# A change to a kernel

A Trainium2 kernel in raw Bass. Each change is traced through the code before it is run; then its result is given, and at the end why.

## The inputs

From the reference program:

~~~python
kernel_name = 'mk_conv_preact_d2_conv_nchw512_r2_ba38c7'
~~~

The reference program's inputs, by name, type and shape:

~~~text
x: float32 [4, 256, 32, 32]
L0_conv_ln_w: float32 [256]
L0_conv_ln_b: float32 [256]
L0_conv_q_w: float32 [256, 256]
L0_conv_k_w: float32 [256, 256]
L0_conv_v_w: float32 [256, 256]
L0_conv_o_w: float32 [256, 256]
L0_conv_W1: float32 [8, 32, 32]
L0_conv_b1: float32 [8, 1, 32]
L0_conv_ttt_ln_w: float32 [8, 32]
L0_conv_ttt_ln_b: float32 [8, 32]
L0_conv_lr_w: float32 [8, 1, 256]
L0_conv_lr_b: float32 [8, 1, 1]
L0_conv_tok_idx_delta: float32 [16]
L0_conv_post_w: float32 [256]
L0_conv_post_b: float32 [256]
L1_conv_W: float32 [256, 281]
L1_conv_bias: float32 [256]
~~~

## The kernel

This version passes the check below. Parts that the changes do not touch are left out, as marked.

~~~python
from contextlib import ExitStack
import numpy as np
import concourse.bass as bass
from concourse import mybir
F32 = mybir.dt.float32
ALU = mybir.AluOpType
ACT = mybir.ActivationFunctionType
AX = mybir.AxisListType
ds = bass.ds
P = 128
B, C, H, W_ = 4, 256, 32, 32
N = H * W_
NT = B * N
J = C // P
NH, HD, CS = 8, 32, 16
NC = N // CS
E = 2
BLK = 512
NBLK = NT // BLK
PER = N // BLK
GROUP = 8
KS = 5
S = KS * KS
PAD = KS // 2
RB = 4
NRB = H // RB
XW = W_ + 2 * PAD
# ... lines 28 to 40 left out
def build(nc, x, out, wq, wk, wv, wo, wlr, wx, ws, params, consts, rope):
    ctx = ExitStack()
    with ctx:
        def sb(name, shape):
            return ctx.enter_context(nc.sbuf_tensor(name, shape, F32))
        def sem(name):
            return ctx.enter_context(nc.semaphore(name))
        X = sb("X", [P, J, NT])
        KP = sb("KP", [P, J, NT])
        QP = sb("QP", [P, J, NT])
        TK = sb("TK", [P, J, 2, NT])
        TT, KN = TK[:, :, 0, :], TK[:, :, 1, :]
# ... lines 53 to 57 left out
        def pcol(name, i=0, n=1, rows=P):
            at = PARAM_AT[name][0] + i
            return par[0:rows, at:at + n]
# ... lines 61 to 65 left out
        gn_a, gn_c = scol(B * J), scol(B * J)
# ... lines 67 to 101 left out
        PS = ctx.enter_context(nc.psum_tensor("PS", [P, 8, BLK], F32))
# ... lines 103 to 105 left out
        pick = sb("pick", [P, 4, P])
        def ccol(name, i=0, n=None, rows=P):
            at, w = CONST_AT[name]
            n = w - i if n is None else n
            return cst[0:rows, at + i:at + i + n]
        ident, mean_c, mean_g = ccol("ident"), ccol("mean_c"), ccol("mean_g")
        def group_norm(block, src, tag, extra_vector=None, extra_loads=None, have_stats=False):
            s_bn, s_mv, s_g1, s_gc, s_dev, s_g2, s_var, s_sd, s_r, s_a = (
                sem(f"{tag}_{n}") for n in ("bn", "mv", "g1", "gc", "dev", "g2", "var", "sd", "r", "a"))
            s_in = [sem(f"{tag}_in{b}") for b in range(B)]
            s_par = sem(f"{tag}_par")
# ... lines 117 to 122 left out
            def _(dve):
                for b in range(0 if have_stats else B):
                    for j in range(J):
                        if extra_loads:
                            dve.wait_ge(s_in[b], 16)
                        for h in range(PER):
                            nc.vector.bn_stats(
                                st[:, b, h, j, :],
                                src[:, j, b * N + h * BLK:b * N + (h + 1) * BLK]).then_inc(s_bn, 1)
# ... lines 132 to 145 left out
                nc.vector.tensor_tensor(gdev, gdev, gdev, ALU.mult).then_inc(s_dev, 1)
                dve.wait_ge(s_g2, 1)
                nc.vector.tensor_tensor(gdev, PS[:, 1, 0:B * J], g2[:, :, 1], ALU.add).then_inc(s_var, 1)
                dve.wait_ge(s_sd, 1)
                nc.vector.reciprocal(gn_a, gn_a).then_inc(s_r, 1)
                dve.wait_ge(s_r, 1)
                nc.vector.scalar_tensor_tensor(gn_c, g2[:, :, 0], -1.0, gn_a, ALU.mult, ALU.mult
# ... lines 153 to 162 left out
            def _(act):
# ... lines 164 to 167 left out
                nc.scalar.activation(gn_a, gdev, ACT.Sqrt, bias=eps5).then_inc(s_sd, 1)
        xv = x.rearrange("b (j p) n -> p j b n", p=P)
        carve = Carve()
        cosT, sinT = carve(N), carve(N)
        sq = carve(J, BLK)
        sd = carve(P)
# ... lines 174 to 179 left out
        s_k0 = sem("s_k0")
        s_pick = sem("pick_rows")
        s_wl0 = sem("wl_zero")
        s_w, s_rt, s_sp2 = sem("s_w"), sem("ropetab"), sem("spread_table")
        FIRST = CONST_AT["spread"][0]
        def first_loads(sp, s_in, s_par):
            sp.dma_start(X[:, :, 0:N], xv[:, :, 0, :]).then_inc(s_in[0], 16)
            sp.dma_start(par[:, :], params).then_inc(s_par, 16)
            sp.dma_start(cst[:, 0:FIRST], consts[:, 0:FIRST]).then_inc(s_par, 16)
            for b in range(1, B):
                sp.dma_start(X[:, :, b * N:(b + 1) * N], xv[:, :, b, :]).then_inc(s_in[b], 16)
# ... lines 191 to 198 left out
        with nc.Block() as block:
            s_d = sem("derive")
            def derive(dve, s_par):
# ... lines 202 to 207 left out
                nc.vector.tensor_scalar(neg_g, pcol("g", 0, E), -1.0, None, ALU.mult).then_inc(s_d, 1)
                nc.vector.tensor_tensor(bbg, pcol("bb", 0, E), pcol("g", 0, E), ALU.mult).then_inc(s_d, 1)
                nc.vector.tensor_tensor(g2row, pcol("g_row", 0, HD), pcol("g_row", 0, HD), ALU.mult
                                        ).then_inc(s_d, 1)
                n[0] = 3
                link(nc.vector.tensor_tensor(tok, ccol("inv_t"), pcol("delta", 0, CS), ALU.add))
                link(nc.vector.tensor_scalar(tok, tok, 0.0, None, ALU.max))
                link(nc.vector.tensor_tensor(
                    amask.rearrange("p (e t) -> p e t", e=E),
                    ccol("causal").rearrange("p (e t) -> p e t", e=E),
                    tok.unsqueeze(1).broadcast_to([P, E, CS]), ALU.mult))
                link(nc.vector.tensor_scalar(amask, amask, -1.0, None, ALU.mult))
                link(nc.vector.tensor_scalar(upd_mask, ccol("emask"), tok[:, CS - 1:CS], -1.0,
                                             ALU.mult, ALU.mult))
                link(nc.vector.tensor_scalar(ones_blk[:, :], ccol("chunk_ones"), tok[:, CS - 1:CS], -1.0,
                                             ALU.mult, ALU.mult))
                w1 = pcol("w1", 0, J * HD).rearrange("p (j d) -> p j d", d=HD)
                link(nc.vector.tensor_reduce(gdev[:, 0:J], w1, AX.X, ALU.add))
                link(nc.vector.tensor_reduce(gdev[:, J:J + 1], pcol("b1_row", 0, HD), AX.X, ALU.add))
                link(nc.vector.scalar_tensor_tensor(
                    w0.rearrange("p (j d) -> p j d", d=HD),
                    gdev[:, 0:J].unsqueeze(2).broadcast_to([P, J, HD]), -1.0 / HD, w1, ALU.mult, ALU.add))
                link(nc.vector.scalar_tensor_tensor(
                    b0, gdev[:, J:J + 1].broadcast_to([P, HD]), -1.0 / HD, pcol("b1_row", 0, HD),
                    ALU.mult, ALU.add))
            @block.gpsimd
            def _(pool):
# ... lines 235 to 238 left out
                pool.memset(pick[:, :, :], 0.0).then_inc(s_pick, 1)
                pool.wait_ge(s_pick, 1)
                for g in range(4):
                    pool.memset(pick[HD * g:HD * g + 1, g, :], 1.0).then_inc(s_pick, 1)
# ... lines 243 to 248 left out
        def layer_norm(tag, src, sq, sd, eps, w, b, scale, spread_bank, ready=None, sums=None, at=None):
            q = {n: sem(f"{tag}_{n}") for n in ("in", "mean", "xc", "sq", "var", "sd", "rs", "wide", "xh", "xn", "add",
                                               "addsq")}
            def tile(i, j):
                return src[:, j, ds((i if at is None else at[i]) * BLK, BLK)]
            def act_a(act, i):
                for j in range(J):
                    scale(act, i, j).then_inc(q["in"], 1)
            def pool_sum(pool, i, first):
                mean, there = value(pool, i + 0), value(pool, i * J + J)
                pool.wait_ge(s_k0, 2)
                pool.wait_ge(q["in"], there)
                if not first:
                    pool.wait_ge(q["mean"], mean)
                nc.gpsimd.tensor_tensor(sums[0], tile(i, 0), tile(i, 1), ALU.add).then_inc(q["add"], 1)
            def pool_sum_squares(pool, i, first):
                var, there = value(pool, i + 0), value(pool, i * J + J)
                pool.wait_ge(s_k0, 2)
                pool.wait_ge(q["sq"], there)
                if not first:
                    pool.wait_ge(q["var"], var)
                nc.gpsimd.tensor_tensor(sums[1], sq[:, 0, :], sq[:, 1, :], ALU.add).then_inc(q["addsq"], 1)
            def pe_mean(pe, i, first):
                if not first:
                    pe.wait_ge(q["xc"], i * J)
                if sums:
                    pe.wait_ge(q["add"], i + 1)
                    nc.tensor.matmul(PS[:, 0, :], mean_c, sums[0], start=True, stop=True
                                     ).then_inc(q["mean"], 1)
                    return
                pe.wait_ge(ready or q["in"], i * J + J)
                for j in range(J):
                    m = nc.tensor.matmul(PS[:, 0, :], mean_c, tile(i, j), start=(j == 0), stop=(j == J - 1))
                m.then_inc(q["mean"], 1)
            def dve_center(dve, i):
                dve.wait_ge(q["mean"], i + 1)
                for j in range(J):
                    nc.vector.tensor_tensor(tile(i, j), tile(i, j), PS[:, 0, :], ALU.subtract
                                            ).then_inc(q["xc"], 1)
            def act_square(act, i, first):
                if not first:
                    act.wait_ge(q["addsq" if sums else "var"], i + 0)
                for j in range(J):
                    act.wait_ge(s_k0, 2)
                    act.wait_ge(q["xc"], i * J + j + 1)
                    nc.scalar.activation(sq[:, j, :], tile(i, j), ACT.Square).then_inc(q["sq"], 1)
            def pe_var(pe, i, first):
                if not first:
                    pe.wait_ge(q["xh"], i * J)
                if sums:
                    pe.wait_ge(q["addsq"], i + 1)
                else:
                    pe.wait_ge(q["sq"], i * J + J)
                parts = (sums[1],) if sums else (sq[:, 0, :], sq[:, 1, :])
                for k, v in enumerate(parts):
                    for g in range(4):
                        m = nc.tensor.matmul(PS[HD * g:HD * g + HD, 1, 0:P], mean_c[:, 0:HD],
                                             v[:, g * P:(g + 1) * P], start=(k == 0),
                                             stop=(k == len(parts) - 1), skip_group_check=True)
                m.then_inc(q["var"], 1)
            def act_sd(act, i, first):
                act.wait_ge(q["var"], i + 1)
                if not first:
                    act.wait_ge(q["wide"], i + 0)
                nc.scalar.activation(sd, PS[:, 1, 0:P], ACT.Sqrt, bias=eps).then_inc(q["sd"], 1)
            def dve_invert(dve, i):
                dve.wait_ge(q["sd"], i + 1)
                nc.vector.reciprocal(sd, sd).then_inc(q["rs"], 1)
            def pe_widen(pe, i, first):
                if first:
                    pe.wait_ge(s_pick, 5)
                pe.wait_ge(q["rs"], i + 1)
# ... lines 321 to 334 stand in the diff
                    act.wait_ge(q["xh"], i * J + j + 1)
                    nc.scalar.activation(tile(i, j), tile(i, j), ACT.Identity, scale=pcol(w, j),
                                         bias=pcol(b, j)).then_inc(q["xn"], 1)
            return q, tile, act_a, pe_mean, dve_center, act_square, pe_var, act_sd, dve_invert, pe_widen, dve_scale, \
                act_affine, pool_sum, pool_sum_squares
        ga8 = sb("ga8", [P, 2, J, NBLK])
        def spread_gn(dve, s):
            for k, src in enumerate((gn_a, gn_c)):
                for j in range(J):
                    nc.vector.tensor_copy(
                        ga8[:, k, j, :].rearrange("p (b h) -> p b h", h=PER),
                        src.rearrange("p (b j) -> p b j", j=J)[:, :, j].unsqueeze(2).broadcast_to([P, B, PER])
                    ).then_inc(s, 1)
        s_sp, s_qperm = sem("gn_spread"), sem("qperm")
        with nc.Block() as block:
            q1, xt, act_a, pe_mean, dve_center, act_square, pe_var, act_sd, dve_invert, pe_widen, dve_scale, \
                act_affine, pool_sum, pool_sum_squares = \
                layer_norm("ln1", X, sq, sd, eps5, "ln_w", "ln_b",
                           lambda act, i, j: nc.scalar.activation(
                               X[:, j, ds(i * BLK, BLK)], X[:, j, ds(i * BLK, BLK)], ACT.Identity,
                               scale=ga8[:, 0, j, ds(i, 1)], bias=ga8[:, 1, j, ds(i, 1)]),
                           1, sums=(sum_x, sum_sq))
            s_proj, s_kc, s_ksw, s_ksin, s_rope, s_tt, s_lr, s_kperm, s_ttf, s_tr, s_sig, s_spread, s_lrh = (
                sem(n) for n in ("proj", "kc", "ksw", "ksin", "rope", "tt", "lr", "kperm", "ttf", "lr_tr", "sig",
                                 "lr_spread", "lr_h"))
            NPJ = 7
            def rate_rows(i):
                if isinstance(i, int) and i == 0:
                    return lrt[:, 0:P]
                return X[:, 0, ds((i - 1) * BLK, P)]
            @block.sync
            def _(sp):
                def permute(i, first):
                    if not first:
                        sp.wait_ge(s_kperm, i * 128)
                    sp.wait_ge(s_rope, i * 2 * J + J)
                    for k in range(J):
                        for a2 in range(2):
                            for e in range(E):
                                a = 2 * k + a2
                                r = 2 * HD * a2 + HD * e
                                sp.dma_start(KN[HD * a:HD * a + HD, e, ds(i * BLK, BLK)],
                                             KP[r:r + HD, k, ds(i * BLK, BLK)]).then_inc(s_kperm, 16)
                permute(0, True)
                with sp.Fori(1, NBLK) as i:
                    permute(i, False)
                sp.wait_ge(s_kperm, NBLK * 128)
                sp.wait_ge(s_sp2, 16)
            @block.tensor
            def _(pe):
                pe.wait_ge(s_w, 64)
                def proj(i, m, first):
                    if m < 2 * J:
                        lhs = lambda j: wkv[:, j, m * P:(m + 1) * P]
                    else:
                        lhs = lambda j: wvw[:, j, (m - 2 * J) * P:(m - 2 * J + 1) * P]
                    if not first:
                        if m < 2 * J:
                            pe.wait_ge(s_ksw, (i - 1) * (2 * J) + m + 1)
                        else:
                            pe.wait_ge(s_tt, (i - 1) * J + m - 2 * J + 1)
                        if m == 0:
                            pe.wait_ge(s_lr, i + 0)
                    for j in range(J):
                        mm = nc.tensor.matmul(PS[:, 2 + m, :], lhs(j), xt(i, j), start=(j == 0), stop=(j == J - 1))
                    mm.then_inc(s_proj, 1)
                def rates(i):
                    pe.wait_ge(s_ksw, value(pe, i * (2 * J) + 1))
                    for j in range(J):
                        for g in range(4):
                            mm = nc.tensor.matmul(PS[HD * g:HD * g + HD, 2, 0:P], wl[:, j, :],
                                                  xt(i, j)[:, g * P:(g + 1) * P], start=(j == 0),
                                                  stop=(j == J - 1), skip_group_check=True)
# ... lines 408 to 429 left out
                pe.wait_ge(q1["xh"], NBLK * J)
# ... lines 431 to 446 left out
            def _(dve):
                def rope_in(i, m, first):
# ... lines 449 to 453 left out
                    nc.vector.tensor_tensor(kc[:, t, :], PS[:, 2 + m, :], cosT[:, h], ALU.mult).then_inc(s_kc, 1)
                    nc.vector.stream_shuffle(ksw[:, t, :], PS[:, 2 + m, :], swap).then_inc(s_ksw, 1)
                def finish_target(i):
                    dve.wait_ge(s_kperm, i * 128 + 128)
                    for j in range(J):
                        dve.wait_ge(s_tt, i * J + j + 1)
                        nc.vector.scalar_tensor_tensor(TT[:, j, ds(i * BLK, BLK)], KN[:, j, ds(i * BLK, BLK)],
                                                       pcol("g", j), TT[:, j, ds(i * BLK, BLK)],
                                                       ALU.mult, ALU.add).then_inc(s_ttf, 1)
# ... lines 463 to 494 left out
            def _(pool):
                def rope_out(i, m):
# ... lines 497 to 502 left out
                    nc.gpsimd.tensor_tensor(ksw[:, t, :], ksw[:, t, :], sinT[:, h], ALU.mult).then_inc(s_ksin, 1)
                    pool.wait_ge(s_rt, 32)
                    pool.wait_ge(s_ksin, done)
                    nc.gpsimd.tensor_tensor(dst, ksw[:, t, :], kc[:, t, :], ALU.add).then_inc(s_rope, 1)
# ... lines 507 to 524 left out
            def _(act):
                def v_out(i, j):
                    act.wait_ge(s_proj, i * NPJ + 2 * J + j + 2)
                    nc.scalar.activation(TT[:, j, ds(i * BLK, BLK)], PS[:, 2 + 2 * J + j, :], ACT.Identity,
                                         scale=neg_g[:, j:j + 1], bias=bbg[:, j:j + 1]).then_inc(s_tt, 1)
# ... lines 530 to 587 left out
        sq, sd = carve(J, BLK), carve(P)
        spare = KP[:, :, :].rearrange("p j n -> p (j n)")[:, 3 * J * (H + 2 * PAD) * W_:]
        wxt = spare[:, 0:J * C].rearrange("p (j c) -> p j c", j=J)
        wsw = spare[:, J * C:J * C + C]
        s_w2 = sem("w2")
        s_pre, s_wo, s_o, s_oc, s_x1, s_st2 = (sem(n) for n in ("pre", "wo", "o", "oc", "x1", "stats2"))
        ORDER = [i * PER + h for h in range(PER) for i in range(B)]
        s_xr = [sem(f"xr{b}") for b in range(B)]
        def gain(act, i, j):
            return nc.scalar.activation(blk_of(TT[:, j, :], ORDER[i]), blk_of(TT[:, j, :], ORDER[i]), ACT.Identity,
                                        scale=pcol("g", j), bias=pcol("bb", j))
        q2, ot, act_a, pe_mean, dve_center, act_square, pe_var, act_sd, dve_invert, pe_widen, \
            dve_scale, act_affine, _, _ = \
            layer_norm("ln2", TT, sq, sd, eps6, "post_w", "post_b", gain,
                       4, ready=s_pre, at=ORDER)
        with nc.Block() as block:
            names = ("init wcopy bcopy kt2 qt2 qr kr tkh khx base qbase corr s1 am z p sq ss sz zc v sd r ts y yp m u u2 "
                     "yl c w yc gl upd attn zq sqq ssq sdq rq zn zt ot").split()
            q = {n: sem(f"scan_{n}") for n in names}
# ... lines 607 to 623 left out
            def _(pe):
                for k in range(J):
                    nc.tensor.matmul(PS[:, WB + k, 0:B * HD].rearrange("p (b d) -> p b d", b=B), ident,
                                     w0[:, k * HD:(k + 1) * HD].unsqueeze(1).broadcast_to([P, B, HD]),
                                     start=True, stop=True, skip_group_check=True)
                nc.tensor.matmul(PS[:, BB, 0:B * HD].rearrange("p (b d) -> p b d", b=B), ident,
                                 b0.unsqueeze(1).broadcast_to([P, B, HD]), start=True, stop=True,
                                 skip_group_check=True).then_inc(q["init"], 1)
                def base(n, p, ready, state):
# ... lines 633 to 637 left out
                    for b in range(B):
                        for k in range(J):
                            for a2 in range(2):
                                r, a = 2 * HD * a2, 2 * k + a2
                                mm = nc.tensor.matmul(
# ... lines 643 to 645 left out
                                    skip_group_check=True)
                    mm.then_inc(q["base"], 1)
                def grads(width, bank, p, part):
                    for b in range(B):
                        for a in range(4):
                            mm = nc.tensor.matmul(PS[HD * a:HD * a + HD, bank, b * width:b * width + HD],
# ... lines 652 to 654 left out
                                                  start=False, stop=True, skip_group_check=True)
                    return mm
                def update(p):
                    for b in range(B):
                        for a in range(4):
                            k, a2 = divmod(a, 2)
                            nc.tensor.matmul(PS[2 * HD * a2:2 * HD * a2 + 2 * HD, WB + k, b * HD:b * HD + HD],
                                             KHX[p][HD * a:HD * a + HD, b, :, :].rearrange("p e d -> p (e d)"),
                                             GL[p][HD * a:HD * a + HD, b, :],
                                             start=False, stop=True, skip_group_check=True)
                    for a in range(4):
                        rows = slice(HD * a, HD * a + HD)
                        mm = nc.tensor.matmul(PS[rows, BB, 0:B * HD], ones_blk[rows, rows],
                                              GL[p][rows, :, :].rearrange("p b d -> p (b d)"),
                                              start=False, stop=True, skip_group_check=True)
                    mm.then_inc(q["upd"], 1)
                def body(c, p):
# ... lines 672 to 694 left out
                    for b in range(B):
                        for k in range(J):
                            for a2 in range(2):
                                r, a = 2 * HD * a2, 2 * k + a2
                                mm = nc.tensor.matmul(
# ... lines 700 to 702 left out
                                    skip_group_check=True)
# ... lines 704 to 732 left out
            def _(dve):
# ... lines 734 to 740 left out
                def out_rows(c, p):
# ... lines 742 to 744 left out
                    nc.vector.tensor_tensor(ZQ[p], PS[:, QB[p], 0:B * HD].rearrange("p (b d) -> p b d", b=B),
                                            Bs[p], ALU.add).then_inc(q["zq"], 1)
                def out_var(c):
                    dve.wait_ge(q["sqq"], c + 1)
                    nc.vector.tensor_reduce(ssq, SQQ, AX.X, ALU.add).then_inc(q["ssq"], 1)
# ... lines 750 to 757 left out
                def body(c, p):
# ... lines 759 to 764 left out
                    nc.vector.tensor_tensor(Z1, zb, Bs[1 - p] if past(c, 1) else Bs[0], ALU.add
                                            ).then_inc(q["z"], 1)
                    dve.wait_ge(q["z"], c + 1)
                    nc.vector.tensor_tensor(PZ, Z1, g2row.unsqueeze(1).broadcast_to([P, B, HD]), ALU.mult
                                            ).then_inc(q["p"], 1)
                    nc.vector.tensor_reduce(sz, Z1, AX.X, ALU.add).then_inc(q["sz"], 1)
                    dve.wait_ge(q["sq"], c + 1)
                    nc.vector.tensor_reduce(ss, SQ, AX.X, ALU.add).then_inc(q["ss"], 1)
                    dve.wait_ge(q["sz"], c + 1)
                    nc.vector.scalar_tensor_tensor(ZC, bc(sz), -1.0 / HD, Z1, ALU.mult, ALU.add
# ... lines 775 to 779 left out
                    dve.wait_ge(q["sd"], c + 1)
                    dve.wait_ge(q["tkh"], c + 1)
                    nc.vector.tensor_tensor(TS, TKH[p][:, 0, :, :], bc(sd1), ALU.mult).then_inc(q["ts"], 1)
# ... lines 783 to 790 left out
                    nc.vector.tensor_tensor(YY[:, 0, :, :], PZ, TS, ALU.add).then_inc(q["y"], 1)
                    dve.wait_ge(q["y"], c + 1)
                    dve.wait_ge(q["zc"], c + 1)
                    nc.vector.tensor_tensor(YY[:, 1, :, :], YY[:, 0, :, :], ZC, ALU.mult).then_inc(q["yp"], 1)
                    dve.wait_ge(q["yp"], c + 1)
                    nc.vector.tensor_reduce(sums, YY.rearrange("p s b d -> p (s b) d"), AX.X, ALU.add
# ... lines 797 to 799 left out
                    nc.vector.scalar_tensor_tensor(
                        cc.rearrange("p s b -> p (s b)"), sums, -1.0 / HD,
                        lead.rearrange("p s b -> p (s b)"), ALU.mult, ALU.mult).then_inc(q["c"], 1)
                    dve.wait_ge(q["c"], c + 1)
                    nc.vector.tensor_tensor(WX, ZC, bc(cc[:, 1, :]), ALU.mult).then_inc(q["w"], 1)
                    dve.wait_ge(q["yl"], c + 1)
                    nc.vector.tensor_tensor(YC, YL, bc(cc[:, 0, :]), ALU.add).then_inc(q["yc"], 1)
                    dve.wait_ge(q["w"], c + 1)
                    dve.wait_ge(q["yc"], c + 1)
                    nc.vector.tensor_tensor(GL[p], WX, YC, ALU.add).then_inc(q["gl"], 1)
# ... lines 810 to 834 left out
                def statistics(i):
                    for m in range(J):
                        dve.wait_ge(s_x1, i * J + m + 1)
                        nc.vector.bn_stats(
                            stat.rearrange("p (k s) -> p k s", s=6)[:, ORDER[i] * J + m, :],
                            blk_of(KN[:, m, :], ORDER[i])).then_inc(s_st2, 1)
# ... lines 841 to 853 left out
            def _(pool):
                def blocks(c, p):
                    if past(c, 2):
                        pool.wait_ge(q["base"], c - 1)
                    nc.gpsimd.tensor_tensor(
                        KT2[p], chunk(KP, c).unsqueeze(2).broadcast_to([P, J * B, E, CS]),
                        ccol("emask_k").unsqueeze(1).unsqueeze(3).broadcast_to([P, J * B, E, CS]),
                        ALU.mult).then_inc(q["kt2"], 1)
# ... lines 862 to 866 left out
                def masks(c, p):
# ... lines 868 to 870 left out
                    nc.gpsimd.tensor_tensor(
                        AM[p].rearrange("p b s e t -> p (b s) e t"),
                        S1[p].unsqueeze(2).broadcast_to([P, 2 * B, E, CS]),
                        mask2.rearrange("p (k e t) -> p k e t", e=E, t=CS), ALU.mult).then_inc(q["am"], 1)
                def out_norm(c, p):
                    if past(c, 1):
                        pool.wait_ge(q["zt"], c + 0)
                    nc.gpsimd.tensor_tensor(ZN, ZQ[p], bc(sdq[1 - p]), ALU.mult).then_inc(q["zn"], 1)
                def body(c, p):
# ... lines 880 to 883 left out
                    nc.gpsimd.tensor_tensor(lead[:, 0, :], var1[p], lrh[:, ds(c, 1), :].squeeze(1), ALU.mult
                                            ).then_inc(q["u"], 1)
                    pool.wait_ge(q["u"], c + 1)
                    nc.gpsimd.tensor_tensor(lead[:, 1, :], var1[p], lead[:, 0, :], ALU.mult).then_inc(q["u2"], 1)
                    pool.wait_ge(q["y"], c + 1)
                    nc.gpsimd.tensor_tensor(YL, YY[:, 0, :, :], bc(lead[:, 0, :]), ALU.mult).then_inc(q["yl"], 1)
# ... lines 890 to 902 left out
                def pre(i):
                    for j in range(J):
                        pool.wait_ge(q2["in"], i * J + j + 1)
                        pool.wait_ge(s_qperm, 16 * 2 * J * E)
                        nc.gpsimd.tensor_tensor(blk_of(TT[:, j, :], ORDER[i]), blk_of(TT[:, j, :], ORDER[i]),
                                                blk_of(X[:, j, :], ORDER[i]), ALU.add).then_inc(s_pre, 1)
                def residual(i):
                    pool.wait_ge(s_xr[ORDER[i] // PER], 16)
                    for m in range(J):
                        pool.wait_ge(s_oc, i * J + m + 1)
                        nc.gpsimd.tensor_tensor(blk_of(KN[:, m, :], ORDER[i]), blk_of(X[:, m, :], ORDER[i]),
                                                blk_of(KN[:, m, :], ORDER[i]), ALU.add).then_inc(s_x1, 1)
# ... lines 915 to 929 left out
            def _(act):
# ... lines 931 to 938 left out
                def khx(c, p):
                    act.wait_ge(q["tkh"], c + 1)
                    for e in range(E):
                        kx = nc.scalar.activation(KHX[p][:, :, e, :], TKH[p][:, 1, :, :], ACT.Copy,
                                                  scale=upd_mask[:, e:e + 1])
# ... lines 944 to 949 left out
                def qt2(c, p):
                    if past(c, 2):
                        act.wait_ge(q["qbase"], c - 1)
                    for e in range(E):
                        a = nc.scalar.activation(QT2[p][:, :, e, :], chunk(QP, c), ACT.Copy,
                                                 scale=ccol("emask_k", e, 1))
# ... lines 956 to 965 left out
                def out_sd(c, p):
# ... lines 967 to 969 left out
                    nc.scalar.activation(sdq[1 - p], ssq, ACT.Sqrt, bias=eps6, scale=1.0 / HD).then_inc(q["sdq"], 1)
# ... lines 971 to 975 left out
                def body(c, p):
# ... lines 977 to 979 left out
                    nc.scalar.activation(sd1, ss, ACT.Sqrt, bias=eps6, scale=1.0 / HD).then_inc(q["sd"], 1)
                    if past(c, 1):
                        act.wait_ge(q["u2"], c + 0)
                    nc.scalar.activation(var1[p], ss, ACT.Identity, bias=eps6, scale=1.0 / HD).then_inc(q["v"], 1)
# ... lines 984 to 1029 left out
                act_square(act, 0, True)
                out_store(NC - 4)
                out_sd(NC - 2, 0)
                out_square(NC - 1, 1)
                out_store(NC - 3)
                out_sd(NC - 1, 1)
                act_sd(act, 0, True)
                out_store(NC - 2)
                act_square(act, 1, False)
                act_affine(act, 0)
                out_store(NC - 1)
                act.wait_ge(q["ot"], NC)
                for i in range(NBLK):
                    follow(i)
                output(NBLK - 1)
            @block.sync
            def _(sp):
                for k in range(J):
                    for a2 in range(2):
                        for e in range(E):
                            a = 2 * k + a2
                            r = 2 * HD * a2 + HD * e
                            sp.dma_start(X[HD * a:HD * a + HD, e, :], QP[r:r + HD, k, :]).then_inc(s_qperm, 16)
                sp.dma_start(wsm[:, :, :], wo).then_inc(s_wo, 16)
                sp.wait_ge(s_qperm, 16 * 2 * J * E)
                sp.wait_ge(q["tkh"], NC)
                for b in range(B):
                    sp.dma_start(KN[:, :, b * N:(b + 1) * N], xv[:, :, b, :]).then_inc(s_xr[b], 16)
                sp.wait_ge(q["qbase"], NC)
                sp.dma_start(wxt, wx).then_inc(s_w2, 16)
                sp.dma_start(wsw[0:S, :], ws).then_inc(s_w2, 16)
        with nc.Block() as block:
            group_norm(block, KN, "gn2", have_stats=True)
        flat = lambda t: t[:, :, :].rearrange("p j n -> p (j n)")
        NXP = J * XW * W_
        XP = [flat(KP)[:, s * NXP:(s + 1) * NXP].rearrange("p (j r x) -> p j r x", j=J, x=W_)
              for s in range(3)]
        NG = NRB * KS * XW
        GW = KS * W_
        G = flat(QP)[:, 0:NG]
        STAGES = [(NRB * KS, XW, 16, 20), (NRB * KS, 20, 8, 12), (NRB * KS, 12, 4, 8),
                  (NRB * KS, 8, 2, 6), (NRB * KS, 6, 1, KS)]
        FIRST_BIT = 2
        carve = Carve()
        DST, SRC = [], [G.rearrange("p (r w) -> p r w", w=XW)]
        at = [flat(QP), NG]
        for k, (r, w, _, kept) in enumerate(STAGES):
            n = r * kept
            if at[1] + n > J * NT:
                at = [TT[:, 0, :], 0]
            DST.append(at[0][:, at[1]:at[1] + n].rearrange("p (r w) -> p r w", w=kept))
            if k + 1 < len(STAGES):
                SRC.append(at[0][:, at[1]:at[1] + n].rearrange("p (r w) -> p r w", w=STAGES[k + 1][1]))
            at[1] += n
        TMP = [flat(X)[:, k * 2048:k * 2048 + r * kept].rearrange("p (r w) -> p r w", w=kept)
               for k, (r, w, _, kept) in zip((0, 1, 2, 0, 1), STAGES)]
        YB = [TT[:, 1, s * 2048:(s + 1) * 2048].rearrange("p (k n) -> p k n", k=PER * J)
              for s in range(2)]
        DN = carve(NRB, S)
        DSQ = carve(NRB, S)
        nrm = carve(NRB)
        DT = carve(N)
        ov = out.rearrange("b (j p) n -> p j b n", p=P)
        with nc.Block() as block:
            (s_pad, s_xg, s_gram, s_gs, s_tmp, s_st, s_dsq, s_dss, s_dsd, s_dr, s_dn, s_dt, s_dtc,
             s_conv, s_relu, s_y) = (
                sem(n) for n in ("pad", "xg", "gram", "gs", "btmp", "bstage", "dsq", "dss", "dsd", "dr",
                                 "dn", "dt", "dtc", "conv", "relu", "yfin"))
# ... lines 1098 to 1103 stand in the diff
            def _(sp):
                def store(b, p, h):
                    if b == B - 1 and h == PER - 1:
                        sp.wait_ge(s_ylast, 1)
                        sp.wait_ge(s_y, b * CV + (h + 1) * J - 1)
                    else:
                        sp.wait_ge(s_y, b * CV + (h + 1) * J)
                    for o in range(J):
                        sp.dma_start(ov[:, o, ds(b, 1), h * BLK:(h + 1) * BLK].rearrange("p b n -> p (b n)"),
                                     YB[p][:, h * J + o, :]).then_inc(s_out[p], 16)
                for b in range(B):
                    for h in range(PER):
                        store(b, b % 2, h)
                for p in range(2):
                    sp.wait_ge(s_out[p], 16 * CV * B // 2)
            @block.gpsimd
            def _(pool):
                for p in range(3):
                    nc.gpsimd.memset(XP[p][:, :, 0:PAD, :], 0.0)
                    nc.gpsimd.memset(XP[p][:, :, XW - PAD:XW, :], 0.0)
                g3 = G.rearrange("p (r x) -> p r x", x=XW)
                nc.gpsimd.memset(g3[:, :, 0:PAD], 0.0)
                nc.gpsimd.memset(g3[:, :, XW - PAD:XW], 0.0).then_inc(s_pad, 1)
                def fin(b, p, k):
                    h, o = divmod(k, J)
                    pool.wait_ge(s_relu, b * CV + k + 1)
                    nc.gpsimd.tensor_tensor(YB[p][:, k, :], YB[p][:, k, :],
                                            KN[:, o, ds(b * N + h * BLK, BLK)], ALU.add).then_inc(s_y, 1)
                for b in range(B):
                    for k in range(CV - (b == B - 1)):
                        fin(b, b % 2, k)
            @block.tensor
            def _(pe):
# ... lines 1137 to 1143 stand in the diff
                        for rb in (2 * g, 2 * g + 1):
                            for j in range(J):
                                for r in range(RB):
                                    row = RB * rb + r
                                    mm = nc.tensor.matmul(
                                        PS[W_ * r:W_ * r + W_, g % 2, (rb % 2) * GW:(rb % 2 + 1) * GW],
                                        XP[b % 3][:, j, PAD + row, :],
                                        XP[b % 3][:, j, row:row + KS, :].rearrange("p r x -> p (r x)"),
                                        start=(j == 0), stop=(j == J - 1), skip_group_check=True)
                        mm.then_inc(s_gram, 1)
                def conv(b, k):
                    h, o = divmod(k, J)
                    if b:
                        pe.wait_ge(s_relu, (b - 1) * CV + k + 1)
                    for j in range(J):
                        nc.tensor.matmul(PS[:, CB[k], :], wxt[:, j, o * P:(o + 1) * P],
                                         XP[b % 3][:, j, PAD + 16 * h:PAD + 16 * h + 16, :].rearrange(
                                             "p r x -> p (r x)"), start=(j == 0), stop=False)
                def turn(b):
                    pe.wait_ge(s_dn, b + 1)
                    if b:
                        pe.wait_ge(s_dtc, b * 2)
                    for rb in range(NRB):
                        tr = nc.tensor.transpose(PS[0:S, 4 + rb // 4, (rb % 4) * P:(rb % 4 + 1) * P],
                                                 DN[:, rb, :], ident)
                        if rb % 4 == 3:
                            tr.then_inc(s_dt, 1)
                def described(b, k):
                    h, o = divmod(k, J)
                    pe.wait_ge(s_dtc, b * 2 + h + 1)
                    nc.tensor.matmul(PS[:, CB[k], :], wsw[0:S, o * P:(o + 1) * P],
                                     DT[0:S, h * BLK:(h + 1) * BLK], start=False, stop=True
                                     ).then_inc(s_conv, 1)
                gram(0)
                for b in range(B):
                    if b + 1 < B:
                        gram(b + 1)
                    conv(b, 0)
                    conv(b, 1)
                    turn(b)
                    conv(b, 2)
                    described(b, 0)
                    described(b, 1)
                    conv(b, 3)
                    described(b, 2)
                    described(b, 3)
            @block.vector
            def _(dve):
                def body(b, first):
                    for k, (r, w, sh, kept) in enumerate(STAGES):
                        if k == 0:
                            dve.wait_ge(s_gs, b * (NRB // 2) + NRB // 2)
                        else:
                            dve.wait_ge(s_st, b * NS + k)
                        nc.vector.tensor_scalar(TMP[k], SRC[k][:, :, sh:sh + kept], ccol("shift_on", FIRST_BIT + k, 1), None,
                                                ALU.mult).then_inc(s_tmp, 1)
                        dve.wait_ge(s_tmp, b * NS + k + 1)
                        nc.vector.scalar_tensor_tensor(DST[k], SRC[k][:, :, 0:kept], ccol("shift_off", FIRST_BIT + k, 1),
                                                       TMP[k], ALU.mult, ALU.add).then_inc(s_st, 1)
                    dve.wait_ge(s_st, b * NS + NS)
                    D = DST[-1].rearrange("p (a r) w -> p a (r w)", r=KS)
                    nc.vector.tensor_tensor(DSQ, D, D, ALU.mult).then_inc(s_dsq, 1)
                    dve.wait_ge(s_dsq, b + 1)
                    nc.vector.tensor_reduce(nrm, DSQ, AX.X, ALU.add).then_inc(s_dss, 1)
                    dve.wait_ge(s_dsd, b + 1)
                    nc.vector.reciprocal(nrm, nrm).then_inc(s_dr, 1)
                    dve.wait_ge(s_dr, b + 1)
                    if not first:
# ... lines 1212 to 1217 stand in the diff
                k = CV - 1
                dve.wait_ge(s_relu, B * CV)
                nc.vector.tensor_tensor(YB[1][:, k, :], YB[1][:, k, :], KN[:, J - 1, NT - BLK:NT], ALU.add
# ... lines 1221 to 1230 stand in the diff
                            bias=gn_c[:, b * J + j:b * J + j + 1]).then_inc(s_xg, 1)
                def evacuate(b):
                    if b:
                        act.wait_ge(s_st, (b - 1) * NS + 1)
                    for g in range(NRB // 2):
                        act.wait_ge(s_gram, b * (NRB // 2) + g + 1)
                        nc.scalar.activation(
                            G.rearrange("p (a r x) -> p a r x", a=NRB, x=XW)[:, 2 * g:2 * g + 2, :, PAD:PAD + W_]
                            .rearrange("p a r x -> p (a r) x"),
                            PS[:, g % 2, 0:2 * GW].rearrange("p (r x) -> p r x", x=W_), ACT.Copy
                        ).then_inc(s_gs, 1)
                def norm(b):
                    act.wait_ge(s_dss, b + 1)
                    nc.scalar.activation(nrm, nrm, ACT.Sqrt, bias=eps6).then_inc(s_dsd, 1)
                def descriptor(b):
                    if b:
                        act.wait_ge(s_conv, b * CV)
                    for h in range(2):
                        act.wait_ge(s_dt, b * 2 + h + 1)
                        nc.scalar.activation(DT[0:S, h * BLK:(h + 1) * BLK], PS[0:S, 4 + h, :], ACT.Copy
                                             ).then_inc(s_dtc, 1)
                def relu(b):
                    p = b % 2
                    if b >= 2:
                        act.wait_ge(s_out[p], (b // 2) * 16 * CV)
                    for k in range(CV):
                        h, o = divmod(k, J)
# ... lines 1258 to 1264 stand in the diff
                for b in range(B):
                    if b + 1 < B:
                        evacuate(b + 1)
                    norm(b)
                    if 3 <= b + 2 < B:
                        scale(b + 2)
                    descriptor(b)
                    relu(b)
def constants():
    p = np.arange(P)
    row_e, row_t = (p // CS) % E, p % CS
    c = {}
    c["ident"] = np.eye(P)
    c["mean_c"] = np.full((P, P), 1.0 / C)
    c["mean_g"] = (p[:, None] // GROUP == p[None, :] // GROUP) / GROUP
    c["chunk_ones"] = p[:, None] // CS == p[None, :] // CS
    c["emask"] = row_e[:, None] == np.arange(E)
    c["emask_k"] = ((p // HD) % E)[:, None] == np.arange(E)
    col_e, col_t = np.divmod(np.arange(E * CS), CS)
    c["causal"] = (row_e[:, None] == col_e) & (row_t[:, None] <= col_t)
    c["inv_t"] = np.broadcast_to((1.0 / np.arange(1, CS + 1, dtype=np.float32)), (P, CS))
    r, xx = np.divmod(p, W_)
    bits = np.stack([(r >> 1) & 1, r & 1] + [(xx >> k) & 1 for k in (4, 3, 2, 1, 0)], 1)
    c["shift_on"], c["shift_off"] = bits, 1 - bits
    c["spread"] = np.concatenate([(p[:, None] == n * CS + col_t[None, :]) * (col_e == e) / HD
                                  for n in range(8) for e in range(E)], 1)
    table = np.concatenate([np.asarray(c[k], np.float32).reshape(P, w) for k, w in CONST.items()], 1)
    inv = (1.0 / 10000.0 ** (np.arange(0, HD, 2, dtype=np.float32) / np.float32(HD))).astype(np.float32)
    angle = np.arange(N, dtype=np.float32)[None, :] * inv[:, None]
    cos, sin = np.cos(angle), np.sin(angle)
    rope = np.stack([np.tile(np.concatenate([cos, cos]), (P // HD, 1)),
                     np.tile(np.concatenate([-sin, sin]), (P // HD, 1))], 1)
    return np.ascontiguousarray(table), np.ascontiguousarray(rope.astype(np.float32))
def kernel(x, L0_conv_ln_w, L0_conv_ln_b, L0_conv_q_w, L0_conv_k_w, L0_conv_v_w, L0_conv_o_w, L0_conv_W1,
           L0_conv_b1, L0_conv_ttt_ln_w, L0_conv_ttt_ln_b, L0_conv_lr_w, L0_conv_lr_b,
           L0_conv_tok_idx_delta, L0_conv_post_w, L0_conv_post_b, L1_conv_W, L1_conv_bias):
    import concourse.bacc as bacc
    from concourse.bass_utils import run_bass_kernel_spmd
    a = np.asarray
    paired = [4 * e + 2 * k + a2 for k in range(J) for a2 in range(2) for e in range(E)]
    rows = [4 * e + g for g in range(4) for e in range(E)]
    def stationary(w):
        return np.ascontiguousarray(a(w).T.reshape(J, P, -1).transpose(1, 0, 2))
    def by_head(w):
        return a(w).reshape(NH, HD, C)[paired].reshape(C, C)
    def channels(v):
        return a(v).reshape(J, P).T
    pars = dict(
        ln_w=channels(L0_conv_ln_w), ln_b=channels(L0_conv_ln_b), post_w=channels(L0_conv_post_w),
        post_b=channels(L0_conv_post_b), conv_b=channels(L1_conv_bias),
        g=channels(a(L0_conv_ttt_ln_w).reshape(C)), bb=channels(a(L0_conv_ttt_ln_b).reshape(C)),
        g_row=np.repeat(a(L0_conv_ttt_ln_w)[rows], CS, 0),
        b1_row=np.repeat(a(L0_conv_b1).reshape(NH, HD)[rows], CS, 0),
        delta=np.tile(a(L0_conv_tok_idx_delta)[None], (P, 1)),
        lr_b=np.tile(a(L0_conv_lr_b).reshape(NH, 1), (P // NH, 1)),
        w1=a(L0_conv_W1)[paired].reshape(J, P, HD).transpose(1, 0, 2).reshape(P, J * HD),
    )
    table, rope = constants()
    arrays = dict(
        x=np.ascontiguousarray(a(x).reshape(B, C, N)),
        wq=stationary(by_head(L0_conv_q_w)), wk=stationary(by_head(L0_conv_k_w)),
        wv=stationary(L0_conv_v_w), wo=stationary(L0_conv_o_w),
        wlr=stationary(a(L0_conv_lr_w).reshape(NH, C)),
        wx=stationary(a(L1_conv_W)[:, :C]), ws=np.ascontiguousarray(a(L1_conv_W)[:, C:].T),
        params=np.ascontiguousarray(np.concatenate([pars[k] for k in PARAM], 1)),
        consts=table, rope=rope)
    nc = bacc.Bacc("TRN2", target_bir_lowering=False, num_devices=1)
    order = ["x", "wq", "wk", "wv", "wo", "wlr", "wx", "ws", "params", "consts", "rope"]
    aps = {k: nc.dram_tensor(f"in_{k}", arrays[k].shape, F32, kind="ExternalInput").ap() for k in order}
    o = nc.dram_tensor("out_0", (B, C, N), F32, kind="ExternalOutput").ap()
# ... lines 1335 to 1337 left out
    return r.results[0]["out_0"].reshape(B, C, H, W_)
~~~

## The check

Each version is built for the chip and then run in the instruction-level simulator with its race detector on. The run must end, and the outputs must be finite and agree with the reference within bounds. A version can fail by a data race, a semaphore race, a deadlock, NaN or inf, wrong values, a read of memory that it has not written, or a refusal by the build. The simulator fills memory that was never written with NaN and refuses most reads of bytes that still belong to an earlier tile. The race detector takes semaphore waits and drains, with what follows from them, as order. Queue order serves between TensorE's matmuls and transposes, except in the row-tile case below; on another engine it does not order a compute instruction's write after an earlier compute instruction's read, whatever the distance. It also counts as data races, when nothing orders them, two engines on one PSUM bank and 32-partition quadrant, reads included; two matmuls from different row tiles of one tiling mode into one bank and quadrant; and two Pool instructions in which different Q7 cores both read or both write the same 16 partitions, the cores being counted from each operand's start partition. A wait on an engine's compute instruction covers its earlier compute instructions. Most reads of SBUF or PSUM bytes last written under another tensor's name are refused, padding included.

## Change 1, to the kernel above

~~~diff
--- before.py
+++ after.py
@@ -321,14 +321,24 @@
                 if not first:
                     pe.wait_ge(q["xh"], i * J)
                 for g in range(4):
-                    m = nc.tensor.matmul(PS[:, spread_bank, g * P:(g + 1) * P], pick[:, g, :], sd,
-                                         start=True, stop=True, skip_group_check=True)
+                    if spread_bank == 1:
+                        m = nc.tensor.matmul(PS[:, 1, g * P:(g + 1) * P], pick[:, g, :], sd,
+                                             start=True, stop=True, skip_group_check=True)
+                    else:
+                        rows = slice(HD * g, HD * g + HD)
+                        m = nc.tensor.matmul(PS[:, spread_bank + g, 0:P], pick[rows, g, :], sd[rows, :],
+                                             start=True, stop=True, skip_group_check=True)
                 m.then_inc(q["wide"], 1)
             def dve_scale(dve, i):
                 dve.wait_ge(q["wide"], i + 1)
                 for j in range(J):
-                    nc.vector.tensor_tensor(tile(i, j), tile(i, j), PS[:, spread_bank, :], ALU.mult
-                                            ).then_inc(q["xh"], 1)
+                    if spread_bank == 1:
+                        nc.vector.tensor_tensor(tile(i, j), tile(i, j), PS[:, 1, :], ALU.mult
+                                                ).then_inc(q["xh"], 1)
+                    else:
+                        quarters = tile(i, j).rearrange("p (g n) -> p g n", g=4)
+                        nc.vector.tensor_tensor(quarters, quarters, PS[:, spread_bank:spread_bank + 4, 0:P],
+                                                ALU.mult).then_inc(q["xh"], 1)
             def act_affine(act, i):
                 for j in range(J):
                     act.wait_ge(s_k0, 2)
@@ -1098,6 +1108,7 @@
             s_out = [sem(f"out{s}") for s in range(2)]
             s_ylast = sem("ylast")
             NS = len(STAGES)
+            s_x0 = sem("x0_dve")
             CV = PER * J
             CB = (2, 3, 6, 7)
             @block.sync
@@ -1137,7 +1148,9 @@
                 pe.wait_ge(s_w2, 32)
                 pe.wait_ge(s_pad, 1)
                 def gram(b):
-                    pe.wait_ge(s_xg, b * J + J)
+                    if b == 0:
+                        pe.wait_ge(s_x0, 1)
+                    pe.wait_ge(s_xg, b * J + 1 if b == 0 else b * J + J - 1)
                     for g in range(NRB // 2):
                         if b or g >= 2:
                             pe.wait_ge(s_gs, b * (NRB // 2) + g - 1)
@@ -1212,6 +1225,9 @@
                         dve.wait_ge(s_dt, b * 2)
                     nc.vector.tensor_tensor(DN, D, nrm.unsqueeze(2).broadcast_to([P, NRB, S]), ALU.mult
                                             ).then_inc(s_dn, 1)
+                j = J - 1
+                nc.vector.tensor_scalar(XP[0][:, j, PAD:PAD + H, :].rearrange("p r x -> p (r x)"), KN[:, j, 0:N],
+                                        gn_a[:, j:j + 1], gn_c[:, j:j + 1], ALU.mult, ALU.add).then_inc(s_x0, 1)
                 body(0, True)
                 with dve.Fori(1, B) as b:
                     body(b, False)
@@ -1221,10 +1237,10 @@
                                         ).then_inc(s_ylast, 1)
             @block.scalar
             def _(act):
-                def scale(b):
+                def scale(b, n=J):
                     if b >= 3:
                         act.wait_ge(s_conv, (b - 2) * CV)
-                    for j in range(J):
+                    for j in range(n):
                         nc.scalar.activation(
                             XP[b % 3][:, j, PAD:PAD + H, :].rearrange("p r x -> p (r x)"),
                             KN[:, j, b * N:(b + 1) * N], ACT.Identity, scale=gn_a[:, b * J + j:b * J + j + 1],
@@ -1258,7 +1274,7 @@
                         act.wait_ge(s_conv, b * CV + k + 1)
                         nc.scalar.activation(YB[p][:, k, :], PS[:, CB[k], :], ACT.Relu,
                                              bias=pcol("conv_b", o)).then_inc(s_relu, 1)
-                scale(0)
+                scale(0, 1)
                 scale(1)
                 evacuate(0)
                 scale(2)
~~~

### Trace

1. Hunks in order.
 - Hunk 1, `pe_widen`: with `spread_bank == 1` the old matmul stays. Otherwise four matmuls with K = 32 take `pick[rows, g, :]` and `sd[rows, :]` and write columns 0:128 of bank `spread_bank + g`.
 - Hunk 1, `dve_scale`: the other arm reads `PS[:, spread_bank:spread_bank + 4, 0:P]` against `quarters` of the tile.
 - Hunk 2: new semaphore `s_x0`.
 - Hunk 3, `gram`: new wait on `s_x0` for b = 0, and new thresholds on `s_xg`.
 - Hunk 4: a DVE `tensor_scalar` writes `XP[0][:, 1, PAD:PAD+H, :]` before `body(0, True)`.
 - Hunks 5 and 6: `scale(b, n=J)`, and `scale(0, 1)` replaces `scale(0)`.

2. Which callers meet the new arm? `layer_norm("ln1", ...)` passes 1 for `spread_bank`, so its code is unchanged. `layer_norm("ln2", ...)` passes 4. Bank indices are therefore 4, 5, 6 and 7 for g = 0..3, and the slice 4:8 ends exactly at the eight banks of `PS`. For ln2 `at=ORDER`, a Python list, so i is an integer and `tile(i, j)` is a plain slice of 512 columns. `rearrange("p (g n) -> p g n", g=4)` gives [128, 4, 128], the same shape as the PSUM operand.

3. Are the values the same? `pick` is zeroed, then `pick[HD * g:HD * g + 1, g, :]` is set to 1.0, so plane g has one row of ones, row 32g. The old product was row 32g of `sd` on all 128 output partitions. Rows 32g..32g+31 contain that row, and the other 31 rows of the plane are zeros. The new product is the same, without the zero terms outside the slice. Rows of `sd` come from `pe_var`, which writes `PS[HD * g:HD * g + HD, 1, 0:P]` for token quarter g; `act_sd` and `dve_invert` cover all 128 rows. Bank 4+g then holds quarter g, and `quarters[:, g, :]` is tokens g*128 onward. The match is right.

4. Is the operand form legal? Both inputs start at the same partition, 0, 32, 64 or 96, with K = 32 and M = 128, N = 128. Each output lies in one bank. The DVE instruction has one PSUM input and one SBUF input and writes SBUF; the Trainium skill's PSUM page limits a VectorE instruction to one tensor input from PSUM, which holds. The page of advanced details says one instruction may read several PSUM banks on trn2.

5. Do the four row tiles collide? The PSUM page states that two TensorE writes from different row tiles of one tiling mode into one bank and quadrant collide. Here g = 0 writes bank 4, g = 1 bank 5, g = 2 bank 6, g = 3 bank 7, so no bank sees two row tiles within one trip. On trip i+1 the same g meets the same bank, and `pe.wait_ge(q["xh"], i * J)` stands before the writes. The old columns of one bank would have collided; the new banks are what avoids it. The `then_inc` on the g = 3 matmul stands for all four, since matmuls complete in issue order.

6. First trip: widen(0) waits `q["rs"] >= 1`; DVE waits `wide >= 1` and increments `xh` to 2. Trip 1 waits `xh >= 2`, so both reads of banks 4..7 are finished. Trip 7 waits `xh >= 14`. The read-before-rewrite order covers all four banks, as the one DVE instruction reads all of them. Start flags are True everywhere, so old bits do not matter.

7. Who else uses banks 5, 6 and 7 in the scan block? This is the sharpest question. `WB`, `BB`, `QB` and the banks of the output projection are defined in lines left out. What can be tested is the tail. On ACT `act_sd(act, 0, True)` comes after `out_sd(NC - 1, 1)`. That waits for the last sum of squares, which follows `q["zq"]`, the last read of `QB[p]` on DVE. `pe_widen(0)` waits `rs`, which follows `sd` on ACT, so every read of the QB banks is over. The QB results come from PE after the state reads, so the state banks' use for output is over too.

8. What remains is `out_store(NC - 2)` and `out_store(NC - 1)`, which come after `act_sd(act, 0, True)` on ACT, and the later `output(i)` of the projection. If either touched a bank in 5..7, it would conflict with the widen or the DVE read. No printed line puts them in 5..7. The suspicion stays open, not established.

9. Does the DVE write fill the half that ACT dropped? `scale(0, 1)` writes j = 0 only. The DVE instruction uses j = J - 1 = 1, source `KN[:, 1, 0:N]`, scalars `gn_a[:, 1:2]` and `gn_c[:, 1:2]`, with multiply then add. ACT used columns b*J + j = 1 with Identity, so the value agrees. Both pointer scalars are fp32. `gn_a` and `gn_c` were written in the gn2 block, which has closed; ACT reads them in this block too.

10. Is that write disjoint from the Pool memsets? They cover rows 0:2 and 34:36 of each `XP[p]`; DVE covers rows 2..33. `XP[0]` j = 1 lies within the first 2304 columns of `flat(KP)`, and `spare` starts after the three XP planes, so `wxt` and `wsw` are untouched. KN has only readers in this block.

11. Counts on `s_xg`: scale(0,1) gives 1, scale(1) gives 3, scale(2) gives 5, scale(3) gives 7. gram(0) waits 1, gram(1) waits 1*2+1 = 3, gram(2) waits 5, gram(3) waits 7. Each equals the full count after its own batch, so none waits early or for ever. All increments are on ACT.

12. Later reuse: scale(3) rewrites `XP[0]` after `s_conv >= 4`. PE reaches that count after gram(0), which waited `s_x0 >= 1`; so the DVE write is ordered before ACT's write, and conv(0) reads are covered. `conv(0, k)` comes after gram(0) on the same queue, so j = 1 is present for it.

13. Can a cycle form? The new DVE instruction waits on nothing. PE then needs `s_x0` and scale(0,1), both free; `body(0)` waits `s_gs >= 4` from ACT after gram. No cycle. The printed semaphores come to about 150, and this adds one more.

14. Weighing: the `XP[0]` split closes by `pe.wait_ge(s_x0, 1)` and the counts 1, 3, 5, 7. The riskiest new access is the widen into banks 5..7; reuse between trips closes by `pe.wait_ge(q["xh"], i * J)`, while other tenants in the tail depend on unseen bank numbers. On the printed lines a pass is the forecast, with a PSUM data race as the likeliest failure.

Verdict before the run: it passes the check (chance of passing: 70 in 100).

### Result

The version passed the check.

## Why change 1 passed

A near version failed with a semaphore race:

~~~text
SemaphoreRace: PE (I-8735) waits for semaphore $232 xg >= 2, which can be met by Activation (I-9214) (incremented it to 1), DVE (I-9125) (incremented it to 2) and also by Activation (I-9214) (incremented it to 1), Activation (I-9215) (incremented it to 3), Activation (I-9216) (incremented it to 4): on hardware the wait may pass after either.
~~~

From that version to this one (the hunks that bear on the fault; one other is left out):

~~~diff
--- before.py
+++ after.py
@@ -1099,4 +1109,5 @@
             s_ylast = sem("ylast")
             NS = len(STAGES)
+            s_x0 = sem("x0_dve")
             CV = PER * J
             CB = (2, 3, 6, 7)
@@ -1138,5 +1149,7 @@
                 pe.wait_ge(s_pad, 1)
                 def gram(b):
-                    pe.wait_ge(s_xg, b * J + J)
+                    if b == 0:
+                        pe.wait_ge(s_x0, 1)
+                    pe.wait_ge(s_xg, b * J + 1 if b == 0 else b * J + J - 1)
                     for g in range(NRB // 2):
                         if b or g >= 2:
@@ -1215,5 +1228,5 @@
                 j = J - 1
                 nc.vector.tensor_scalar(XP[0][:, j, PAD:PAD + H, :].rearrange("p r x -> p (r x)"), KN[:, j, 0:N],
-                                        gn_a[:, j:j + 1], gn_c[:, j:j + 1], ALU.mult, ALU.add).then_inc(s_xg, 1)
+                                        gn_a[:, j:j + 1], gn_c[:, j:j + 1], ALU.mult, ALU.add).then_inc(s_x0, 1)
                 body(0, True)
                 with dve.Fori(1, B) as b:
~~~

The easiest place to break is the handover of `XP[0]` to `gram(0)`. It now has two producers: ACT writes j = 0 through `scale(0, 1)`, and DVE writes j = 1 with the new `tensor_scalar`. A counting semaphore does not record which engine raised it.

The passing version gives DVE its own semaphore. `gram(0)` executes `pe.wait_ge(s_x0, 1)`, whose one increment is the DVE instruction, and then `s_xg >= 1`, whose increments are all on ACT. Later batches reach 3, 5 and 7 on `s_xg`, exactly what `b * J + J - 1` asks for b = 1, 2 and 3.

The near version ended the DVE instruction with `.then_inc(s_xg, 1)` and waited `b * J + J`, which is 2 for b = 0. The message lists ACT (I-9214) with DVE (I-9125) as one way to meet that wait, and ACT I-9214, I-9215 and I-9216 without DVE as another. By the second way PE could read the j = 1 half before DVE had written it. ACT can get there, since `scale(1)` follows `scale(0, 1)` in its queue and does not depend on DVE.

The deciding rule comes from the message: a wait must not be satisfiable by different sets of increments, unless each increment that it did not count is ordered after the wait or after the increments that it counted. The code shows the cure in `s_x0`.

The trace in hindsight. The forecast was right. Steps 9, 11 and 12 decided it: the DVE write fills the half that ACT dropped, every `s_xg` increment is on ACT with counts 1, 3, 5, 7 against waits 1, 3, 5, 7, and the later rewrite of `XP[0]` is ordered behind `gram(0)`.

The trip counts, the 2304 columns and the estimate of about 150 semaphores hold on recount.

Steps 7 and 8 rested partly on left-out lines, among them the waits in `out_sd` and the banks of `output`. Step 8 left open a conflict in banks 5 to 7; the pass shows that the checker found none there. What the chip does was not run.

To carry over. When part of one engine's work moves to a second engine, check whether both still raise the semaphore that the consumer waits on, and whether the first engine's later increments could meet the threshold without the second; a separate semaphore and recounted thresholds close this here.
